# A change to a kernel

A Trainium2 kernel in raw Bass. Each change is traced through the code before it is run; then its result is given, and at the end why.

## The inputs

The reference program's inputs, by name, type and shape:

~~~text
x: float32 [4, 32, 32, 768]
L0_conv_Wqkv: float32 [768, 2304]
L0_conv_Wproj: float32 [768, 768]
L0_conv_bproj: float32 [768]
L0_conv_rel_pos_h: float32 [63, 64]
L0_conv_rel_pos_w: float32 [63, 64]
L1_conv_qkv_w: float32 [768, 2304]
L1_conv_qkv_b: float32 [2304]
L1_conv_proj_w: float32 [768, 768]
L1_conv_proj_b: float32 [768]
L1_conv_rel_pos_h: float32 [95, 64]
L1_conv_rel_pos_w: float32 [95, 64]
~~~

## The kernel

This version passes the check below. Parts that the changes do not touch are left out, as marked.

~~~python
from contextlib import ExitStack
import concourse.bass as bass
from concourse import mybir
F32 = mybir.dt.float32
F32R = mybir.dt.float32r
ALU = mybir.AluOpType
ACT = mybir.ActivationFunctionType
AX_X = mybir.AxisListType.X
P = 128
LAYERS, B, HW, C = 2, 4, 32, 768
S = HW * HW
HEADS, HD = 12, 64
PAIRS = HEADS // 2
CT = C // P
TT = S // P
GROUPS = 32
HALF = 512
WC = 256
QKV_CHUNKS, PROJ_CHUNKS = 3 * C // WC, C // WC
CHUNKS = QKV_CHUNKS + PROJ_CHUNKS
OFFS = 2 * HW - 1
SCALE = HD ** -0.5
EPS = 1e-5
STEPS = 8
AHEAD = 2
ORDER = ["SSV2V", "SSV3V", "SS4VV", "S5SVV", "6SSVV7", "SSVRV", "VVSS0", "SSVV1"]
TAKES = [[2], [3], [4, 5], [6], [7], [], [0], [1]]
RECIPS = 2 * 16 * (PAIRS - 1) + 16
REL_BANKS = (0, 1, 2, 3, 6, 7)
V_PLACE = (0, 1, 2, 3, 0, 3)
ROW_AT = 5
def two_layers(nc, x, wqkv, wproj, qk_bias, v_bias, proj_bias, rel, code, ident, member, member_t,
               state):
    with ExitStack() as ctx:
        def sb(name, shape, dt=F32):
            return ctx.enter_context(nc.sbuf_tensor(name, shape, dt))
        def sem(name):
            return ctx.enter_context(nc.semaphore(name))
        sums_dram = nc.dram_tensor("sums_scratch", (LAYERS * B, HEADS, S), F32, kind="Internal").ap()
        recips_dram = nc.dram_tensor("recips_scratch", (LAYERS * B, HEADS, S), F32, kind="Internal").ap()
        qa = [sb("q_even", [P, CT, S]), sb("q_odd", [P, CT, S])]
        xT = qa[0]
        attn = qa[0]
# ... lines 44 to 46 left out
        resid = v32
# ... lines 48 to 50 left out
        xin = qa[1][:, :, :].rearrange("p m s -> p (m s)").rearrange("p (t c) -> p t c", t=TT)
        sumrow = sb("sumrow", [P, S])
# ... lines 53 to 73 left out
        def windows(e, kind, first, count):
            base = tab[own[e], kind, first:first + 1]
            return bass.AP(tensor=base.tensor, offset=base.offset, ap=[list(base.ap[0]), [1, count], [1, HW]])
        R = sb("R", [P, 18 * S], F32R)
        def rtile(i):
            return R[:, i * S:(i + 1) * S]
# ... lines 80 to 85 left out
        def wsplit(slot, low):
            o = (0 if slot else 15 * S) + low * CT * WC
            return R[:, o:o + CT * WC].rearrange("p (k n) -> p k n", k=CT)
        own = [slice(0, HD), slice(HD, P)]
        other = [slice(HD, P), slice(0, HD)]
        first_other = [HD, 0]
        ps = ctx.enter_context(nc.psum_tensor("ps", [P, 8, HALF], F32))
        def D(i):
            return ps[:, 2 * i:2 * i + 2, :].rearrange("p a n -> p (a n)")
        consts = sem("consts")
        small = sem("small")
        rowb_loaded = sem("rowb_loaded")
        x_loaded = sem("x_loaded")
        resid_loaded = sem("resid_loaded")
        copied = sem("copied")
        w_loaded = [sem("w_loaded0"), sem("w_loaded1")]
        primed = sem("primed")
        gate = sem("gate")
        tab_zero = sem("tab_zero")
        tab_ready = sem("tab_ready")
        tr_done = sem("tr_done")
        xt_ready = sem("xt_ready")
        stat_ready = sem("stat_ready")
        aggr_ready = sem("aggr_ready")
        norm_pe = sem("norm_pe")
# ... lines 111 to 121 left out
        rel_act = sem("rel_act")
        rel_dve = sem("rel_dve")
# ... lines 124 to 141 left out
        pv_done = sem("pv_done")
        out_taken = sem("out_taken")
        sum_taken = sem("sum_taken")
        sum_stored = [sem("sum_stored0"), sem("sum_stored1")]
# ... lines 146 to 157 left out
        y_evac = sem("y_evac")
        stored = sem("stored")
        block = ctx.enter_context(nc.Block())
        def rel_out(op, ps, dst, r, base, on_act):
            at = 2 * (r % (HW // 2))
            by_row = r < HW // 2
            q = base + (0 if by_row else HW)
            grid = dst[q:q + HW, :, :].rearrange("p m (h w) -> p m h w", h=HW)
            if by_row:
                out = grid[:, :, at:at + 2, :].rearrange("p m a w -> p a m w")
            else:
                out = grid[:, :, :, at:at + 2].rearrange("p m h a -> p a m h")
            in_ = ps[q:q + HW, REL_BANKS[r % len(REL_BANKS)], 0:2 * CT * HW].rearrange("p (a m w) -> p a m w", a=2, m=CT)
            return op(out, in_, ACT.Copy) if on_act else op(out, in_)
        @block.sync
        def _(sp):
            for dst, src in ((idt, ident), (codes, code), (memb, member), (membt, member_t)):
                sp.dma_start(dst[tuple([slice(None)] * len(dst.shape))], src).then_inc(consts, 16)
            sp.dma_start(xin, x[0].rearrange("(t p) c -> p t c", p=P)).then_inc(x_loaded, 16)
            def load_chunk(n, layer, j):
                sp.wait_ge(ws_ready, CHUNKS * n + j + 1)
                sp.sem_inc(gate, 1)
                w, c0 = (wqkv, j * WC) if j < QKV_CHUNKS else (wproj, (j - QKV_CHUNKS) * WC)
                src = w[bass.ds(layer, 1), :, c0:c0 + WC].rearrange("a (k p) n -> p (a k) n", p=P)
                sp.dma_start(wraw[:, j % 2, :, :], src).then_inc(w_loaded[j % 2], 16)
            load_chunk(0, 0, 0)
            load_chunk(0, 0, 1)
            sp.dma_start(state[0:B], x).then_inc(copied, 16)
            with sp.Fori(0, LAYERS * B) as lb:
                layer = lb // B
                sp.dma_start(tab[:, :, :], rel[bass.ds(layer, 1)].rearrange("a p r n -> p (a r) n")).then_inc(small, 16)
                sp.dma_start(qkb[:, :], qk_bias[bass.ds(layer, 1)].rearrange("a p m -> p (a m)")).then_inc(small, 16)
                sp.dma_start(rowb[:, :], v_bias[bass.ds(layer, 1)].to_broadcast([P, C])).then_inc(rowb_loaded, 16)
                for j in range(2, QKV_CHUNKS):
                    load_chunk(lb, layer, j)
                sp.wait_ge(v_evac, CT * (lb + 1))
                sp.sem_inc(gate, 1)
                sp.dma_start(rowb[:, :], proj_bias[bass.ds(layer, 1)].to_broadcast([P, C])).then_inc(rowb_loaded, 16)
                load_chunk(lb, layer, QKV_CHUNKS)
                load_chunk(lb, layer, QKV_CHUNKS + 1)
                with sp.Fori(0, PAIRS - 1) as p:
                    for e in range(2):
                        sp.wait_ge(sum_taken, 2 * (2 * (PAIRS * lb + p) + e) + 4)
                        sp.sem_inc(gate, 1)
                        r = first_other[e]
                        sp.dma_start(sums_dram[bass.ds(lb, 1), bass.ds(2 * p + e, 1), :].rearrange("a h s -> (a h) s"),
                                     sumrow[r:r + 1, :]).then_inc(sum_stored[e], 16)
                    for e in range(2):
                        sp.wait_ge(sum_stored[e], 16 * ((PAIRS - e) * lb + p) + 32)
                        sp.sem_inc(gate, 1)
                    sp.dma_start(rs[:, :], sums_dram[bass.ds(lb, 1), bass.ds(2 * p, 2)].rearrange("a h s -> (a h s)").rearrange("(p n) -> p n", p=P)).then_inc(rs_loaded, 16)
                    sp.wait_ge(rs_ready, PAIRS * lb + p + 1)
                    sp.sem_inc(gate, 1)
                    sp.dma_start(recips_dram[bass.ds(lb, 1), bass.ds(2 * p, 2)].rearrange("a h s -> (a h s)").rearrange("(p n) -> p n", p=P), rs[:, :]).then_inc(rs_stored, 16)
                    sp.wait_ge(rs_stored, 16 * (PAIRS * lb + p + 1))
                    sp.sem_inc(gate, 1)
                    for e in range(2):
                        src = recips_dram[bass.ds(lb, 1), bass.ds(2 * p + e, 1), :].rearrange("a h s -> (a h) s").to_broadcast([HD, S])
                        sp.dma_start(recip[own[e], bass.ds(p, 1), :].rearrange("p a s -> p (a s)"), src).then_inc(recip_loaded, 16)
                h = HEADS - 2
                sp.wait_ge(sum_taken, 2 * (HEADS * lb + h) + 4)
                sp.sem_inc(gate, 1)
                sp.dma_start(sums_dram[bass.ds(lb, 1), h], sumrow[HD:HD + 1, :]).then_inc(sum_stored[0], 16)
                sp.wait_ge(sum_stored[0], 16 * PAIRS * (lb + 1) + 16)
                sp.sem_inc(gate, 1)
                sp.dma_start(rs[:, 0:S // P], sums_dram[bass.ds(lb, 1), h].rearrange("a s -> (a s)").rearrange("(p n) -> p n", p=P)).then_inc(rs_loaded, 16)
                sp.wait_ge(rs_ready, PAIRS * (lb + 1))
                sp.sem_inc(gate, 1)
                sp.dma_start(recips_dram[bass.ds(lb, 1), h].rearrange("a s -> (a s)").rearrange("(p n) -> p n", p=P), rs[:, 0:S // P]).then_inc(rs_stored, 16)
                sp.wait_ge(rs_stored, 16 * PAIRS * (lb + 1))
                sp.sem_inc(gate, 1)
                sp.dma_start(sumrow[own[0], :], recips_dram[bass.ds(lb, 1), h].to_broadcast([HD, S])).then_inc(recip_loaded, 16)
                load_chunk(lb, layer, QKV_CHUNKS + 2)
                following = (lb + 1) % (LAYERS * B) // B
                load_chunk(lb + 1, following, 0)
                load_chunk(lb + 1, following, 1)
                sp.wait_ge(y_evac, CT * (lb + 1) + 2)
                sp.sem_inc(gate, 1)
                sp.dma_start(state[bass.ds(lb + B, 1)].rearrange("a (t p) c -> p (a t) c", p=P), resid[:, :, :]).then_inc(stored, 16)
            sp.wait_ge(stored, 16 * LAYERS * B + 16)
            sp.sem_inc(gate, 1)
        @block.tensor
        def _(pe):
            def three(out, a, b, first, last):
                pe.matmul(out, a[0], b[0], start=first, stop=False)
                pe.matmul(out, a[0], b[1], start=False, stop=False)
                return pe.matmul(out, a[1], b[0], start=False, stop=last)
            def transposed_weights_tile(slot, m, dst, image):
                cols = slice(m * P, (m + 1) * P)
                for half in range(2):
                    toks = slice(half * HALF, (half + 1) * HALF)
                    for k in range(CT):
                        if image is not None and half == 0:
                            pe.wait_ge(xs_ready, CT * image + k + 1)
                        last = three(dst[:, toks], (wsplit(slot, 0)[:, k, cols], wsplit(slot, 1)[:, k, cols]),
                                     (xh[k][:, toks], xl[k][:, toks]), k == 0, k == CT - 1)
                return last
            def token_group(slot, half, k, dst):
                for i in range(4):
                    toks = slice((4 * half + i) * P, (4 * half + i + 1) * P)
                    last = three(dst[:, i * WC:(i + 1) * WC], (xh[k][:, toks], xl[k][:, toks]),
                                 (wsplit(slot, 0)[:, k, :], wsplit(slot, 1)[:, k, :]),
                                 k == 0 and i % 2 == 0, k == CT - 1 and i % 2 == 1)
                return last
            def max_tile(e, n, j, first=False):
                if j == 0:
                    pe.wait_ge(qh_ready, n + 1)
# ... lines 265 to 276 left out
            def max_row(e, n):
                pe.wait_ge(max_taken, STEPS * (n + 1))
                pe.matmul(ps[0:TT, 4, 0:P], nmax[:, e, :], idt[:, :], start=True, stop=True).then_inc(row_done, 1)
            def scores(e, n, u, s, i, guarded=True):
                if i == 0 and u == 0:
                    pe.wait_ge(low_ready, 2 * (n + 1))
# ... lines 283 to 295 left out
            def values(e, n, u, s, i):
                half = u // 4
                if i == 0:
                    if u == 0:
                        pe.wait_ge(v0_ready, n + 1)
                    if u % 4 == 0:
                        pe.wait_ge(out_taken, 2 * n + half + 1)
                        pe.wait_ge(sum_taken, 2 * n + half + 1)
                    pe.wait_ge(lo_ready, s + 3)
                out = ps[:, 6 + half, :]
# ... lines 306 to 310 left out
                if i == 1:
                    last.then_inc(pv_done, 1)
            def pair(g, last_pair):
                for t in range(2 * STEPS):
                    e, u = t // STEPS, t % STEPS
                    n, s = 2 * g + e, 2 * STEPS * g + t
                    ahead = 2 if u > ROW_AT else 1
                    parts = {"S": 0, "V": 0}
                    for what in ORDER[u]:
                        if what == "V":
                            values(e, n, u, s, parts["V"])
                        elif what == "S":
                            if not (last_pair and t + AHEAD >= 2 * STEPS):
                                scores((t + AHEAD) // STEPS % 2, 2 * g + (t + AHEAD) // STEPS, (t + AHEAD) % STEPS,
                                       s + AHEAD, parts["S"])
                        elif last_pair and e + ahead > 1:
                            continue
                        elif what == "R":
                            max_row(1 - e, n + 1)
                        else:
                            max_tile((e + ahead) % 2, n + ahead, int(what))
                        if what in parts:
                            parts[what] += 1
            def transposes(n, c, after_attention=True):
                if c == 0:
                    pe.wait_ge(x_loaded, 16 * (n + 1))
                if c == 1 and after_attention:
                    pe.wait_ge(out_taken, 2 * HEADS * n + 2)
                    pe.wait_ge(sum_taken, 2 * HEADS * n + 2)
                if c >= 2:
                    pe.wait_ge(xt_ready, CT * n + c - 1)
                for t in range(TT):
                    last = pe.transpose(D(2 + c % 2)[:, t * P:(t + 1) * P], xin[:, t, c * P:(c + 1) * P], idt[:, :])
                last.then_inc(tr_done, 1)
            def group_sums(n, value):
                if value == 0:
                    pe.wait_ge(xt_ready, CT * (n + 1))
                    pe.wait_ge(aggr_ready, CT * (n + 1))
                else:
                    pe.wait_ge(norm_dve, 7 * n + 5)
                for c in range(CT):
                    moving = cvar[:, c:c + 1] if value else mv[:, c, 0:1]
                    last = pe.matmul(ps[0:GROUPS, 4 + 2 * value, 0:1], memb[:, c, :], moving, start=(c == 0), stop=(c == CT - 1))
                last.then_inc(norm_pe, 1)
            def group_spread(n, value):
                if value == 0:
                    pe.wait_ge(norm_dve, 7 * n + 1)
                else:
                    pe.wait_ge(norm_pool, n + 1)
                for c in range(CT):
                    last = pe.matmul(ps[:, 5 + 2 * value, c:c + 1], membt[:, c, :], gstat[:, 2 * value:2 * value + 1], start=True, stop=True)
                last.then_inc(norm_pe, 1)
# ... lines 363 to 368 left out
            with pe.Fori(0, LAYERS * B) as lb:
                def qk_tile(m):
                    if m % 2 == 0:
                        pe.wait_ge(ws_ready, CHUNKS * lb + m // 2 + 3)
                    last = transposed_weights_tile(m // 2 % 2, m % 2, D(m % 4), lb if m == 0 else None)
                    last.then_inc(mt_done, 1)
                for m in range(CT):
                    if m < 2:
                        pe.wait_ge(y_evac, CT * lb + m + 1)
                    if m >= 4:
                        pe.wait_ge(mt_act, CT * lb + m - 3)
# ... lines 380 to 388 left out
                for r in range(HW):
                    if r >= len(REL_BANKS):
                        pe.wait_ge(rel_act, HW * lb + r - len(REL_BANKS) + 1)
                        pe.wait_ge(rel_dve, HW * lb + r - len(REL_BANKS) + 1)
                    for i in range(2):
                        at = 2 * (r % (HW // 2)) + i
                        back = HW - 1 - at
                        if r < HW // 2:
                            moving, table = grid[:, :, at, :], by_row[:, back, :]
                        else:
                            moving, table = grid[:, :, :, at], by_col[back // 24][:, back % 24, :]
                        M = table.shape[-1]
                        last = pe.matmul(ps[0:M, REL_BANKS[r % len(REL_BANKS)], i * CT * HW:(i + 1) * CT * HW].rearrange("p (m w) -> p m w", m=CT),
                                         table, moving, start=True, stop=True)
                    last.then_inc(rel_done, 1)
                pe.wait_ge(rel_act, HW * (lb + 1))
                pe.wait_ge(rel_dve, HW * (lb + 1))
                for m in range(CT + 1, 2 * CT):
                    if m >= CT + 4:
                        pe.wait_ge(mt_dve, 3 * CT * lb + 2 * CT + m - CT - 3)
                    qk_tile(m)
                n0 = HEADS * lb
                for j in range(CT, QKV_CHUNKS):
                    pe.wait_ge(ws_ready, CHUNKS * lb + j + 3)
                    for half in range(2):
                        d = 2 * (j - CT) + half
                        if d < 4:
                            pe.wait_ge(mt_dve, 3 * CT * lb + 3 * CT - 3 + d)
                        else:
                            pe.wait_ge(v_evac, CT * lb + (1 if d == 4 else 4))
                        for k in range(CT):
                            last = token_group(j % 2, half, k, D(V_PLACE[d]))
# ... lines 421 to 432 left out
                for u in range(AHEAD):
                    for i in range(2):
                        scores(0, n0, u, None, i, guarded=False)
                        if u == 1:
                            max_tile(1, n0 + 1, i)
                pe.wait_ge(v_evac, CT * (lb + 1))
                pe.sem_inc(gate, 1)
                with pe.Fori(0, PAIRS - 1) as p:
                    pair(PAIRS * lb + p, False)
                pair(PAIRS * lb + PAIRS - 1, True)
                pe.wait_ge(probs_ready, 4 * STEPS * PAIRS * (lb + 1))
                n = lb + 1
                between = {(0, 1): lambda: transposes(n, 0), (0, 5): lambda: transposes(n, 1),
                           (1, 1): lambda: transposes(n, 2), (1, 3): lambda: transposes(n, 3),
                           (1, 5): lambda: transposes(n, 4), (2, 1): lambda: transposes(n, 5),
                           (2, 4): lambda: group_sums(n, 0), (3, 0): lambda: group_spread(n, 0),
                           (3, 2): lambda: group_sums(n, 1), (3, 5): lambda: group_spread(n, 1)}
                for d in range(CT):
                    j, half = QKV_CHUNKS + d // 2, d % 2
                    if half == 0:
                        pe.wait_ge(ws_ready, CHUNKS * lb + j + 3)
                    if d >= 2:
                        pe.wait_ge(y_evac, CT * lb + d + 1)
                    for k in range(CT):
                        if d == 0 and k == 0:
                            pe.wait_ge(al_pool, 2 * (lb + 1))
                        if d == 0 and k >= 2:
# ... lines 460 to 470 left out
        def _(act):
            def copy(out, in_):
                return act.activation(out, in_, ACT.Copy)
            def w_high(n, j):
                act.wait_ge(w_loaded[j % 2], 16 * (CHUNKS // 2 * n + j // 2 + 1))
                copy(wsplit(j % 2, 0), wraw[:, j % 2, :, :]).then_inc(wh_ready, 1)
            def x_out(n, c):
                act.wait_ge(tr_done, CT * n + c + 1)
                copy(xT[:, c, :], D(2 + c % 2)).then_inc(xt_ready, 1)
            def key_high(e, pr):
                copy(Kh[e][own[e], :], k32[own[e], bass.ds(pr, 1), :].rearrange("p a s -> p (a s)")).then_inc(kh_ready, 1)
            def query_copy(e, pr):
                copy(Q3[e][own[e], :], qa[e][own[e], bass.ds(pr, 1), :].rearrange("p a s -> p (a s)")).then_inc(q3_ready, 1)
            def split_v(e, pr):
                copy(V1[e][:, :, own[e]], v32[:, :, bass.ds(pr * P + e * HD, HD)]).then_inc(v1_ready, 1)
            def exps(u, s):
                act.wait_ge(sc_done, s + 1)
                act.wait_ge(lo_ready, s + 1)
                act.activation(p32[:, u % 2, :], D(u % 2), ACT.Exp).then_inc(probs_ready, 1)
                act.wait_ge(pv_done, s + 1)
                act.activation(Ph[u % 2], D(u % 2), ACT.Exp).then_inc(probs_ready, 1)
            def out_half(e, pr, s, half):
                act.wait_ge(pv_done, s + 3)
                copy(attn[own[e], bass.ds(pr, 1), half * HALF:(half + 1) * HALF].rearrange("p a s -> p (a s)"),
                     ps[own[e], 6 + half, :]).then_inc(out_taken, 1)
            def attn_high(c, toks=slice(None)):
                copy(xh[c][:, toks], attn[:, c, toks]).then_inc(ah_ready, 1)
            def x_high(n, k):
                act.wait_ge(xn_ready, CT * n + k + 1)
                copy(xh[k], xT[:, k, :]).then_inc(xh_ready, 1)
            def pair(lb, p, last_pair):
                g = PAIRS * lb + p
                for t in range(2 * STEPS):
                    e, u = t // STEPS, t % STEPS
                    n, s = 2 * g + e, 2 * STEPS * g + t
                    if not (last_pair and t + AHEAD >= 2 * STEPS):
                        exps((t + AHEAD) % STEPS, s + AHEAD)
                    if u % 4 == 3 and not (last_pair and e == 1):
                        out_half(e, p, s, u // 4)
                    if u == 1 and not (last_pair and e == 1):
                        act.wait_ge(pv_done, STEPS * n + 2)
                        split_v(1 - e, p + e)
                    if u == ROW_AT and not last_pair:
                        act.wait_ge(sc_done, STEPS * (n + 1))
                        key_high(e, p + 1)
                    if u == 2 and not (last_pair and e == 1):
                        act.wait_ge(sc_done, STEPS * n)
                        query_copy(1 - e, p + e)
                    if last_pair and t == 3:
                        act.wait_ge(q3_ready, HEADS * (lb + 1))
                        act.wait_ge(low_ready, 2 * HEADS * (lb + 1))
                        act.wait_ge(copied, 16)
                        act.dma_start(xin, state[bass.ds(lb + 1, 1)].rearrange("a (t p) c -> p (a t) c", p=P)).then_inc(x_loaded, 16)
                        act.wait_ge(v0_ready, HEADS * (lb + 1))
                        act.dma_start(resid[:, :, :], state[bass.ds(lb, 1)].rearrange("a (t p) c -> p (a t) c", p=P)).then_inc(resid_loaded, 16)
                    if last_pair and t == 7:
                        act.wait_ge(sc_done, STEPS * (n + 1))
                        act.wait_ge(an_ready, PAIRS * lb + 4)
                        attn_high(0)
                    if last_pair and t == 10:
                        w_high(lb, QKV_CHUNKS)
                    if last_pair and t == 9:
                        act.wait_ge(pv_done, STEPS * n + 2)
                        attn_high(1)
                    if last_pair and t in (14, 15):
                        act.wait_ge(sc_done, STEPS * (n + 1))
                        if t == 15:
                            act.wait_ge(an_ready, PAIRS * lb + 5)
                        attn_high(t - 12)
# ... lines 540 to 544 left out
            with act.Fori(0, LAYERS * B) as lb:
                act.wait_ge(y_dead, CT * lb + 1)
                w_high(lb, 1)
                act.wait_ge(small, 32 * (lb + 1))
                act.wait_ge(tab_zero, 2 * (lb + 1))
                for e, at_row, at_col in ((0, 64, 96), (1, 0, 32)):
                    for dst, at, first in ((by_row, at_row, 0), (by_col[0], at_col, 0), (by_col[1], at_col, 24)):
                        kind, count = int(dst is not by_row), dst.shape[1]
                        copy(dst[own[e], :, at:at + HW], windows(e, kind, first, count)).then_inc(tab_ready, 1)
                for m in range(CT):
                    act.wait_ge(mt_done, 2 * CT * lb + m + 1)
                    if m == 0:
                        act.wait_ge(stored, 16 * lb + 16)
                    act.activation(qT[:, m, :], D(m % 4), ACT.Identity, bias=qkb[:, m:m + 1]).then_inc(mt_act, 1)
                    if m % 2:
                        w_high(lb, m // 2 + 2)
                for r in range(HW):
                    act.wait_ge(rel_done, HW * lb + r + 1)
                    rel_out(act.activation, ps, qa[1], r, 0, True).then_inc(rel_act, 1)
                for m in range(CT + 1, 2 * CT, 2):
                    act.wait_ge(mt_done, 2 * CT * lb + m + 1)
                    w_high(lb, m // 2 + 2)
                act.wait_ge(v_done, 5 * lb + 2)
                w_high(lb, QKV_CHUNKS - 1)
                act.wait_ge(v_done, 5 * lb + 4)
                copy(Kh[0][other[0], :], codes[HD:P, :])
                key_high(0, 0)
                act.wait_ge(v_dead, CT * lb + 1)
# ... lines 573 to 582 left out
                attn_high(4)
                act.wait_ge(pv_done, 2 * STEPS * PAIRS * (lb + 1) + 2)
                act.wait_ge(an_ready, PAIRS * (lb + 1))
                act.wait_ge(out_taken, 2 * HEADS * (lb + 1) + 1)
# ... lines 587 to 604 left out
        def _(dve):
            for ring, free in ((ws_ready, 2), (lo_ready, 2), (pv_done, 2), (out_taken, 2), (sum_taken, 2),
                               (y_dead, 1), (y_evac, 2), (stored, 16), (sum_stored[0], 16), (sum_stored[1], 16)):
                dve.sem_inc(ring, free)
            def max_take(e, n, j, first=False):
                dve.wait_ge(max_done, STEPS * n + j + 1)
                dve.tensor_reduce(nmax[:, e, j:j + 1], D(1) if first and j % 2 else D(2), AX_X, ALU.max, negate=True).then_inc(max_taken, 1)
            def low(u, s):
                dve.wait_ge(probs_ready, 2 * (s + 1))
                dve.wait_ge(pv_done, s + 1)
                dve.tensor_tensor(Pl[u % 2], p32[:, u % 2, :], Ph[u % 2], ALU.subtract).then_inc(lo_ready, 1)
            def query_high(e, pr):
                dve.tensor_copy(Qh[e], qa[e][:, bass.ds(pr, 1), :].rearrange("p a s -> p (a s)")).then_inc(qh_ready, 1)
            def row(e, n):
                dve.wait_ge(row_done, n + 1)
                r = first_other[e]
                dve.tensor_tensor(Q3[e][r:r + TT, :].rearrange("p (t q) -> p t q", t=TT),
                                  ps[0:TT, 4:5, 0:P].to_broadcast([TT, TT, P]),
                                  codes[0:TT, :].rearrange("p (t q) -> p t q", t=TT), ALU.mult).then_inc(row_ready, 1)
            def sum_half(e, g, s, half):
                dve.wait_ge(pv_done, s + 3)
                if half == 0:
                    dve.wait_ge(sum_stored[e], 16 * g + 16)
                r = first_other[e]
                dve.tensor_copy(sumrow[r:r + 1, half * HALF:(half + 1) * HALF], ps[r:r + 1, 6 + half, :]).then_inc(sum_taken, 1)
            def invert_row(lb, a, b, last=False):
                e = 1
                half = a // HALF
                inverse = dve.reciprocal(sumrow[own[e], a:b], ps[other[e], 6 + half, a - half * HALF:b - half * HALF])
                if last:
                    inverse.then_inc(sum_taken, 1)
            def norm_half(lb, half):
                e = 1
                cols = slice(half * HALF, (half + 1) * HALF)
                dve.wait_ge(sum_taken, 2 * HEADS * (lb + 1) + half + 1)
                dve.tensor_tensor(attn[own[e], PAIRS - 1, cols], ps[own[e], 6 + half, :], sumrow[own[e], cols],
                                  ALU.mult).then_inc(out_taken, 1)
            def attn_low(lb, c, count, toks=slice(None)):
                dve.wait_ge(ah_ready, 7 * lb + count)
                dve.tensor_tensor(xl[c][:, toks], attn[:, c, toks], xh[c][:, toks], ALU.subtract).then_inc(al_dve, 1)
            def recips(lb, count, cols):
                dve.wait_ge(rs_loaded, 16 * (PAIRS * lb + count))
                dve.reciprocal(rs[:, cols], rs[:, cols]).then_inc(rs_ready, 1)
            def pair(lb, p, last_pair, first_pair=False):
                g = PAIRS * lb + p
                for t in range(2 * STEPS):
                    e, u = t // STEPS, t % STEPS
                    n, s = 2 * g + e, 2 * STEPS * g + t
                    if u == ROW_AT and e == 0 and first_pair:
                        dve.wait_ge(fill_done, 4 * lb + 1)
                    if u == ROW_AT and not (last_pair and e == 1):
                        row(1 - e, n + 1)
                    if u == ROW_AT and not last_pair:
                        dve.wait_ge(sc_done, STEPS * (n + 1))
                        query_high(e, p + 1)
                    ahead = 2 if u > ROW_AT else 1
                    if not (last_pair and e + ahead > 1):
                        for j in TAKES[u]:
                            max_take((e + ahead) % 2, n + ahead, j)
                    if last_pair and t == 12:
                        dve.wait_ge(pv_done, s + 2)
                        dve.wait_ge(sum_stored[0], 16 * PAIRS * (lb + 1) + 16)
                        for i in range(2):
                            a = i * HALF // 4
                            invert_row(lb, a, a + HALF // 4)
                    if u == 6 and not (last_pair and e == 1):
                        sum_half(e, (PAIRS - e) * lb + p, s - 3, 0)
                    if not (last_pair and t + AHEAD >= 2 * STEPS):
                        low((t + AHEAD) % STEPS, s + AHEAD)
                    if u == 7 and not (last_pair and e == 1):
                        sum_half(e, (PAIRS - e) * lb + p, s, 1)
                    if t == 4 and not first_pair:
                        recips(lb, p, slice(None))
                    if last_pair and t == 11:
                        recips(lb, PAIRS, slice(0, S // P))
                    if last_pair and t == 13:
                        for i in range(2, 4):
                            invert_row(lb, i * HALF // 4, (i + 1) * HALF // 4, last=i == 3)
                        norm_half(lb, 0)
                    if last_pair and t == 15:
                        attn_low(lb, 2, 3)
            def x_stats(n, c):
                dve.wait_ge(xt_ready, CT * n + c + 1)
                for half in range(2):
                    dve.bn_stats(stats[:, c, 6 * half:6 * half + 6], xT[:, c, half * HALF:(half + 1) * HALF]).then_inc(stat_ready, 1)
            def x_aggregate(n):
                dve.wait_ge(stat_ready, 2 * CT * (n + 1))
                dve.sem_inc(gate, 1)
                for c in range(CT):
                    dve.bn_aggr(mv[:, c, :], stats[:, c, :]).then_inc(aggr_ready, 1)
            def means_in(n):
                dve.wait_ge(norm_pe, 4 * n + 1)
                dve.tensor_copy(gstat[:, 0:1], ps[0:GROUPS, 4, 0:1]).then_inc(norm_dve, 1)
            def deviations(n):
                dve.wait_ge(norm_pe, 4 * n + 2)
                dve.tensor_copy(cmean[:, :], ps[:, 5, 0:CT]).then_inc(norm_dve, 1)
                dve.wait_ge(norm_dve, 7 * n + 2)
                dve.tensor_tensor(dev[:, :], mv[:, :, 0], cmean[:, :], ALU.subtract).then_inc(norm_dve, 1)
                dve.wait_ge(norm_dve, 7 * n + 3)
                dve.tensor_tensor(dev2[:, :], dev[:, :], dev[:, :], ALU.mult).then_inc(norm_dve, 1)
                dve.wait_ge(norm_dve, 7 * n + 4)
                dve.tensor_tensor(cvar[:, :], dev2[:, :], mv[:, :, 1], ALU.add).then_inc(norm_dve, 1)
            def variances_in(n):
                dve.wait_ge(norm_pe, 4 * n + 3)
                dve.tensor_scalar(gstat[:, 1:2], ps[0:GROUPS, 6, 0:1], EPS, None, ALU.add).then_inc(norm_dve, 1)
            def normalise(n):
                dve.wait_ge(norm_pe, 4 * n + 4)
                dve.tensor_copy(crstd[:, :], ps[:, 7, 0:CT]).then_inc(norm_dve, 1)
                dve.wait_ge(norm_dve, 7 * (n + 1))
                for c in range(CT):
                    dve.tensor_scalar(xT[:, c, :], xT[:, c, :], cmean[:, c:c + 1], crstd[:, c:c + 1],
                                      ALU.subtract, ALU.mult).then_inc(xn_ready, 1)
            def x_low(n, k):
                dve.wait_ge(xh_ready, CT * n + k + 1)
                dve.tensor_tensor(xl[k], xT[:, k, :], xh[k], ALU.subtract).then_inc(xs_ready, 1)
            def y_out(lb, d):
                if d < CT - 1:
                    dve.wait_ge(y_done, (CT - 1) * lb + d + 1)
                else:
                    dve.wait_ge(y_dead, CT * (lb + 1) + 1)
                t0, cols = d % 2 * 4, slice(d // 2 * WC, (d // 2 + 1) * WC)
                out = resid[:, t0:t0 + 4, cols]
                dve.tensor_tensor(out, D(d % 2).rearrange("p (t n) -> p t n", t=4), out, ALU.add).then_inc(y_evac, 1)
            for c in range(CT):
                x_stats(0, c)
# ... lines 730 to 736 left out
            with dve.Fori(0, LAYERS * B) as lb:
# ... lines 738 to 745 left out
                for r in range(HW):
                    dve.wait_ge(rel_done, HW * lb + r + 1)
                    rel_out(dve.tensor_copy, ps, qa[0], r, HD, False).then_inc(rel_dve, 1)
                for m in range(CT):
                    dve.wait_ge(mt_done, 2 * CT * lb + CT + m + 1)
# ... lines 751 to 753 left out
                def v_out(d):
                    if d < CT - 1:
                        dve.wait_ge(v_done, (CT - 1) * lb + d + 1)
                    else:
                        dve.wait_ge(v_dead, CT * (lb + 1))
                    t0, cols = d % 2 * 4, slice(d // 2 * WC, (d // 2 + 1) * WC)
                    bias = rowb[:, cols].rearrange("p (a n) -> p a n", a=1).to_broadcast([P, 4, WC])
                    dve.tensor_tensor(v32[:, t0:t0 + 4, cols], D(V_PLACE[d]).rearrange("p (t n) -> p t n", t=4), bias,
                                      ALU.add).then_inc(v_evac, 1)
# ... lines 763 to 771 left out
                def fill(tile, value):
                    dve.memset(tile.bitcast(F32), value).then_inc(fill_dve, 1)
# ... lines 774 to 778 left out
                dve.wait_ge(v_dead, CT * lb + 2)
                fill(V1[0][:, :, other[0]], 1.0)
                fill(V0[0][:, :, other[0]], 0.0)
                dve.wait_ge(v_dead, CT * lb + 3)
                dve.tensor_copy(Kh[1][other[1], :], codes[HD:P, :]).then_inc(code_ready, 1)
                query_high(1, 0)
                v_out(5)
                max_take(1, n0 + 1, 0)
                low(0, 2 * STEPS * PAIRS * lb)
                max_take(1, n0 + 1, 1)
                low(1, 2 * STEPS * PAIRS * lb + 1)
                pair(lb, 0, False, first_pair=True)
                with dve.Fori(0, PAIRS - 2) as i:
                    pair(lb, i + 1, False)
                pair(lb, PAIRS - 1, True)
                attn_low(lb, 3, 4)
                dve.wait_ge(pv_done, 2 * STEPS * PAIRS * (lb + 1) + 2)
                attn_low(lb, 4, 5)
                attn_low(lb, 5, 6, slice(0, HALF))
                invert_row(lb, HALF, S, last=True)
                norm_half(lb, 1)
                n = lb + 1
                attn_low(lb, 5, 7, slice(HALF, S))
                x_stats(n, 0)
                dve.wait_ge(xb_ready, TT // 2 * (2 * lb + 1))
                y_out(lb, 0)
                for c in range(1, 4):
                    x_stats(n, c)
                dve.wait_ge(xb_ready, TT * (lb + 1))
                y_out(lb, 1)
                for c in range(4, CT):
                    x_stats(n, c)
                x_aggregate(n)
                y_out(lb, 2)
                means_in(n)
                deviations(n)
                variances_in(n)
                y_out(lb, 3)
                normalise(n)
                y_out(lb, 4)
                for k in range(CT):
                    x_low(n, k)
                y_out(lb, 5)
        @block.gpsimd
        def _(pool):
            pool.memset(gstat[:, 3:4], -0.5).then_inc(primed, 1)
            pool.wait_ge(primed, 1)
            def w_low(lb, j):
                pool.wait_ge(wh_ready, CHUNKS * lb + j + 1)
                pool.tensor_tensor(wsplit(j % 2, 1), wraw[:, j % 2, :, :], wsplit(j % 2, 0), ALU.subtract).then_inc(ws_ready, 1)
            def split_qk(e, pr, n, v_tiles=None):
                pool.wait_ge(qh_ready, n + 1)
                pool.tensor_tensor(Ql[e], qa[e][:, bass.ds(pr, 1), :].rearrange("p a s -> p (a s)"), Qh[e],
                                   ALU.subtract).then_inc(low_ready, 1)
                pool.wait_ge(kh_ready, n + 1)
                if v_tiles is not None:
                    pool.wait_ge(v_dead, v_tiles)
                pool.wait_ge(low_ready, 2 * n + 1)
                pool.tensor_tensor(K3[e][own[e], :], k32[own[e], bass.ds(pr, 1), :].rearrange("p a s -> p (a s)"),
                                   Kh[e][own[e], :], ALU.subtract).then_inc(low_ready, 1)
                pool.wait_ge(low_ready, 2 * (n + 1))
                pool.sem_inc(gate, 1)
            def split_v(e, pr, n):
                pool.wait_ge(v1_ready, n + 1)
                pool.tensor_tensor(V0[e][:, :, own[e]], v32[:, :, bass.ds(pr * P + e * HD, HD)], V1[e][:, :, own[e]],
                                   ALU.subtract).then_inc(v0_ready, 1)
            def inverse_deviation(n):
                pool.wait_ge(norm_dve, 7 * n + 6)
                pool.tensor_tensor(gstat[:, 2:3], gstat[:, 1:2], gstat[:, 3:4], ALU.pow).then_inc(norm_pool, 1)
                pool.wait_ge(norm_pool, n + 1)
                pool.sem_inc(gate, 1)
            def fill(tile, value):
                pool.memset(tile.bitcast(F32), value).then_inc(fill_done, 1)
            def normalise(lb, p):
                pool.wait_ge(recip_loaded, RECIPS * lb + 32 * (p + 1))
                pool.wait_ge(out_taken, 2 * HEADS * lb + 4 * (p + 1) + 2)
                tile = attn[:, bass.ds(p, 1), :].rearrange("p a s -> p (a s)")
                pool.tensor_tensor(tile, tile, recip[:, bass.ds(p, 1), :].rearrange("p a s -> p (a s)"), ALU.mult).then_inc(an_ready, 1)
            def attn_low(lb, c):
                pool.wait_ge(ah_ready, 7 * lb + c + 1)
                pool.tensor_tensor(xl[c], attn[:, c, :], xh[c], ALU.subtract).then_inc(al_pool, 1)
            def splits(lb, p, previous):
                for e in range(2):
                    n = HEADS * lb + 2 * p + e
                    split_v(1 - e, p + e, n + 1)
                    split_qk(e, p + 1, n + 2)
                    if previous is not None and e == 0:
                        normalise(lb, previous)
            w_low(0, 0)
            inverse_deviation(0)
            with pool.Fori(0, LAYERS * B) as lb:
                pool.wait_ge(y_dead, CT * lb + 1)
                pool.sem_inc(gate, 1)
                pool.memset(k32_flat, 0.0).then_inc(tab_zero, 1)
                pool.memset(sumrow[:, :], 0.0).then_inc(tab_zero, 1)
                for j in range(1, QKV_CHUNKS):
                    w_low(lb, j)
# ... lines 876 to 895 left out
                tile = attn[own[0], PAIRS - 1, :]
                pool.tensor_tensor(tile, tile, sumrow[own[0], :], ALU.mult).then_inc(an_ready, 1)
                pool.wait_ge(resid_loaded, 16 * (lb + 1))
                pool.wait_ge(rowb_loaded, 32 * (lb + 1))
                for t in range(TT):
                    pool.tensor_tensor(resid[:, t, :], resid[:, t, :], rowb[:, :], ALU.add).then_inc(xb_ready, 1)
                w_low(lb, QKV_CHUNKS + 1)
                w_low(lb, QKV_CHUNKS + 2)
                inverse_deviation(lb + 1)
                w_low(lb + 1, 0)
def kernel(x, L0_conv_Wqkv, L0_conv_Wproj, L0_conv_bproj, L0_conv_rel_pos_h, L0_conv_rel_pos_w,
# ... lines 907 to 910 left out
    def f(a):
        return np.asarray(a)
# ... lines 913 to 938 left out
    ins = [nc.dram_tensor(f"in_{k}", a.shape, mybir.dt.from_np(a.dtype), kind="ExternalInput").ap() for k, a in arrays.items()]
    out = nc.dram_tensor("state", ((LAYERS + 1) * B, S, C), F32, kind="ExternalOutput").ap()
# ... lines 941 to 944 left out
~~~

## The check

Each version is built for the chip and then run in the instruction-level simulator with its race detector on. The run must end, and the outputs must be finite and agree with the reference within bounds. A version can fail by a data race, a semaphore race, a deadlock, NaN or inf, wrong values, a read of memory that it has not written, or a refusal by the build. The simulator fills memory that was never written with NaN and refuses most reads of bytes that still belong to an earlier tile.

## Change 1, to the kernel above

~~~diff
--- before.py
+++ after.py
@@ -21,6 +21,7 @@
 OFFS = 2 * HW - 1
 SCALE = HD ** -0.5
 EPS = 1e-5
+FIRST_PIECES = 3
 STEPS = 8
 AHEAD = 2
 ORDER = ["SSV2V", "SSV3V", "SS4VV", "S5SVV", "6SSVV7", "SSVRV", "VVSS0", "SSVV1"]
@@ -173,7 +174,9 @@
         def _(sp):
             for dst, src in ((idt, ident), (codes, code), (memb, member), (membt, member_t)):
                 sp.dma_start(dst[tuple([slice(None)] * len(dst.shape))], src).then_inc(consts, 16)
-            sp.dma_start(xin, x[0].rearrange("(t p) c -> p t c", p=P)).then_inc(x_loaded, 16)
+            for j in range(FIRST_PIECES):
+                cols = slice(j * C // FIRST_PIECES, (j + 1) * C // FIRST_PIECES)
+                sp.dma_start(xin[:, :, cols], x[0, :, cols].rearrange("(t p) c -> p t c", p=P)).then_inc(x_loaded, 16)
             def load_chunk(n, layer, j):
                 sp.wait_ge(ws_ready, CHUNKS * n + j + 1)
                 sp.sem_inc(gate, 1)
@@ -231,10 +234,13 @@
                 following = (lb + 1) % (LAYERS * B) // B
                 load_chunk(lb + 1, following, 0)
                 load_chunk(lb + 1, following, 1)
-                sp.wait_ge(y_evac, CT * (lb + 1) + 2)
-                sp.sem_inc(gate, 1)
-                sp.dma_start(state[bass.ds(lb + B, 1)].rearrange("a (t p) c -> p (a t) c", p=P), resid[:, :, :]).then_inc(stored, 16)
-            sp.wait_ge(stored, 16 * LAYERS * B + 16)
+                for j in range(PROJ_CHUNKS):
+                    sp.wait_ge(y_evac, CT * lb + 2 * j + 4)
+                    sp.sem_inc(gate, 1)
+                    cols = slice(j * WC, (j + 1) * WC)
+                    sp.dma_start(state[bass.ds(lb + B, 1), :, cols].rearrange("a (t p) c -> p (a t) c", p=P),
+                                 resid[:, :, cols]).then_inc(stored, 16)
+            sp.wait_ge(stored, 16 * PROJ_CHUNKS * LAYERS * B + 16)
             sp.sem_inc(gate, 1)
         @block.tensor
         def _(pe):
@@ -332,8 +338,10 @@
                         if what in parts:
                             parts[what] += 1
             def transposes(n, c, after_attention=True):
-                if c == 0:
-                    pe.wait_ge(x_loaded, 16 * (n + 1))
+                if after_attention and c == 0:
+                    pe.wait_ge(x_loaded, 16 * (n + FIRST_PIECES))
+                if not after_attention and c % 2 == 0:
+                    pe.wait_ge(x_loaded, 16 * (c * FIRST_PIECES // CT + 1))
                 if c == 1 and after_attention:
                     pe.wait_ge(out_taken, 2 * HEADS * n + 2)
                     pe.wait_ge(sum_taken, 2 * HEADS * n + 2)
@@ -401,9 +409,11 @@
                         last = pe.matmul(ps[0:M, REL_BANKS[r % len(REL_BANKS)], i * CT * HW:(i + 1) * CT * HW].rearrange("p (m w) -> p m w", m=CT),
                                          table, moving, start=True, stop=True)
                     last.then_inc(rel_done, 1)
-                pe.wait_ge(rel_act, HW * (lb + 1))
-                pe.wait_ge(rel_dve, HW * (lb + 1))
                 for m in range(CT + 1, 2 * CT):
+                    if m <= CT + 2:
+                        left = HW - 2 if m == CT + 1 else HW
+                        pe.wait_ge(rel_act, HW * lb + left)
+                        pe.wait_ge(rel_dve, HW * lb + left)
                     if m >= CT + 4:
                         pe.wait_ge(mt_dve, 3 * CT * lb + 2 * CT + m - CT - 3)
                     qk_tile(m)
@@ -442,9 +452,9 @@
                 pair(PAIRS * lb + PAIRS - 1, True)
                 pe.wait_ge(probs_ready, 4 * STEPS * PAIRS * (lb + 1))
                 n = lb + 1
-                between = {(0, 1): lambda: transposes(n, 0), (0, 5): lambda: transposes(n, 1),
-                           (1, 1): lambda: transposes(n, 2), (1, 3): lambda: transposes(n, 3),
-                           (1, 5): lambda: transposes(n, 4), (2, 1): lambda: transposes(n, 5),
+                between = {(0, 3): lambda: transposes(n, 0), (1, 2): lambda: transposes(n, 1),
+                           (1, 3): lambda: transposes(n, 2), (1, 4): lambda: transposes(n, 3),
+                           (1, 5): lambda: transposes(n, 4), (2, 0): lambda: transposes(n, 5),
                            (2, 4): lambda: group_sums(n, 0), (3, 0): lambda: group_spread(n, 0),
                            (3, 2): lambda: group_sums(n, 1), (3, 5): lambda: group_spread(n, 1)}
                 for d in range(CT):
@@ -554,7 +564,7 @@
                 for m in range(CT):
                     act.wait_ge(mt_done, 2 * CT * lb + m + 1)
                     if m == 0:
-                        act.wait_ge(stored, 16 * lb + 16)
+                        act.wait_ge(stored, 16 * PROJ_CHUNKS * lb + 16)
                     act.activation(qT[:, m, :], D(m % 4), ACT.Identity, bias=qkb[:, m:m + 1]).then_inc(mt_act, 1)
                     if m % 2:
                         w_high(lb, m // 2 + 2)
@@ -627,17 +637,11 @@
                     dve.wait_ge(sum_stored[e], 16 * g + 16)
                 r = first_other[e]
                 dve.tensor_copy(sumrow[r:r + 1, half * HALF:(half + 1) * HALF], ps[r:r + 1, 6 + half, :]).then_inc(sum_taken, 1)
-            def invert_row(lb, a, b, last=False):
-                e = 1
-                half = a // HALF
-                inverse = dve.reciprocal(sumrow[own[e], a:b], ps[other[e], 6 + half, a - half * HALF:b - half * HALF])
-                if last:
-                    inverse.then_inc(sum_taken, 1)
             def norm_half(lb, half):
-                e = 1
                 cols = slice(half * HALF, (half + 1) * HALF)
+                dve.reciprocal(sumrow[own[1], cols], ps[other[1], 6 + half, :]).then_inc(sum_taken, 1)
                 dve.wait_ge(sum_taken, 2 * HEADS * (lb + 1) + half + 1)
-                dve.tensor_tensor(attn[own[e], PAIRS - 1, cols], ps[own[e], 6 + half, :], sumrow[own[e], cols],
+                dve.tensor_tensor(attn[own[1], PAIRS - 1, cols], ps[own[1], 6 + half, :], sumrow[own[1], cols],
                                   ALU.mult).then_inc(out_taken, 1)
             def attn_low(lb, c, count, toks=slice(None)):
                 dve.wait_ge(ah_ready, 7 * lb + count)
@@ -661,12 +665,6 @@
                     if not (last_pair and e + ahead > 1):
                         for j in TAKES[u]:
                             max_take((e + ahead) % 2, n + ahead, j)
-                    if last_pair and t == 12:
-                        dve.wait_ge(pv_done, s + 2)
-                        dve.wait_ge(sum_stored[0], 16 * PAIRS * (lb + 1) + 16)
-                        for i in range(2):
-                            a = i * HALF // 4
-                            invert_row(lb, a, a + HALF // 4)
                     if u == 6 and not (last_pair and e == 1):
                         sum_half(e, (PAIRS - e) * lb + p, s - 3, 0)
                     if not (last_pair and t + AHEAD >= 2 * STEPS):
@@ -677,12 +675,8 @@
                         recips(lb, p, slice(None))
                     if last_pair and t == 11:
                         recips(lb, PAIRS, slice(0, S // P))
-                    if last_pair and t == 13:
-                        for i in range(2, 4):
-                            invert_row(lb, i * HALF // 4, (i + 1) * HALF // 4, last=i == 3)
-                        norm_half(lb, 0)
-                    if last_pair and t == 15:
-                        attn_low(lb, 2, 3)
+                    if last_pair and t in (14, 15):
+                        attn_low(lb, t - 12, t - 11)
             def x_stats(n, c):
                 dve.wait_ge(xt_ready, CT * n + c + 1)
                 for half in range(2):
@@ -791,11 +785,11 @@
                 with dve.Fori(0, PAIRS - 2) as i:
                     pair(lb, i + 1, False)
                 pair(lb, PAIRS - 1, True)
-                attn_low(lb, 3, 4)
                 dve.wait_ge(pv_done, 2 * STEPS * PAIRS * (lb + 1) + 2)
                 attn_low(lb, 4, 5)
+                dve.wait_ge(sum_stored[0], 16 * PAIRS * (lb + 1) + 16)
+                norm_half(lb, 0)
                 attn_low(lb, 5, 6, slice(0, HALF))
-                invert_row(lb, HALF, S, last=True)
                 norm_half(lb, 1)
                 n = lb + 1
                 attn_low(lb, 5, 7, slice(HALF, S))
@@ -816,9 +810,10 @@
                 y_out(lb, 3)
                 normalise(n)
                 y_out(lb, 4)
-                for k in range(CT):
+                for k in range(CT - 1):
                     x_low(n, k)
                 y_out(lb, 5)
+                x_low(n, CT - 1)
         @block.gpsimd
         def _(pool):
             pool.memset(gstat[:, 3:4], -0.5).then_inc(primed, 1)
~~~

### Trace

1. Hunks in order.
 - `FIRST_PIECES = 3` is added.
 - The first `xin` load becomes three DMAs, all incrementing `x_loaded`.
 - The store of `resid` becomes three column pieces on `stored`, gated by `y_evac`.
 - `transposes` gets new `x_loaded` thresholds.
 - The wait after the rel loop splits into 30 before m=7 and 32 before m=8.
 - `between` moves the transposes.
 - Act's `stored` threshold is scaled by `PROJ_CHUNKS`.
 - `invert_row` goes; `norm_half` does the whole reciprocal from PSUM bank 6 or 7 into `sumrow`.
 - `attn_low` for tiles 2 and 3 moves to t=14 and 15, and the `sum_stored[0]` and `pv_done` waits at t=12 go.
 - The last `x_low` follows `y_out(lb, 5)`.

2. Load pieces: shapes and final count. The pieces cover columns 0-255, 256-511 and 512-767. Tile c reads columns 128c to 128c+127, so tiles 0,1 use piece 0, tiles 2,3 piece 1 and tiles 4,5 piece 2. The thresholds `16 * (c * FIRST_PIECES // CT + 1)` give 16, 32, 48 for c = 0, 2, 4. For later images, `16 * (n + FIRST_PIECES)` at n=1 is 64 = 48 + 16 for the one Act load; at n=8 it is 176 = 48 + 128. The totals agree.

3. Are the intermediate thresholds sound? SP issues
`sp.dma_start(xin[:, :, cols], ...).then_inc(x_loaded, 16)` three times with no wait between them. All three are in flight on one semaphore. The Trainium skill's DMA page says each of up to 16 engines posts its own +1, that completion is not FIFO per issuing engine, and that with two DMAs in flight on one semaphore a wait for the first one's count can pass on the later one's increments. At c=0 PE needs 16, which may be made of, say, 15 increments of piece 0 and one of piece 1, or of a whole later piece. The transpose then reads columns 0-127 with piece 0 not fully landed. At c=2 the value 32 can likewise be reached by pieces 0 and 2. Only 48 identifies a complete set.

4. Could something else order those pieces? Between the issues there is no SP wait, and the pieces go to disjoint columns, so no data dependency exists. PE's only other wait for c=0 with `after_attention=False` would be in omitted lines near the first call; those cannot tie a given piece to the value 16 unless they cover all three pieces, which would make the new threshold pointless. The surrounding code treats such cases differently: `small` is awaited at 32 for both its DMAs, weight slots have `w_loaded[0]` and `w_loaded[1]`, and sums have `sum_stored[0]` and `sum_stored[1]`. The finding is a wait that different increments can meet.

5. Store pieces. `y_evac` starts at 2 by `dve.sem_inc`. For lb=0, j=0,1,2 wait for 4, 6, 8, that is, y_out 0-1, 0-3, 0-5. y_out(d) writes columns `d // 2`, halves of t by `d % 2`, so each pair completes one piece. y_out 2 writes other columns than store 0 reads. For lb=7 the last wait is 42 + 8 = 50 = 2 + 48.

6. Does `stored` have the same trouble? Act waits for 48·lb + 16; the initial 16 plus three stores per earlier image is exactly that. Stores of image lb need its y_out, which comes after Act's wait. So only the full total can meet it. The end waits for 400 = 16 + 384. This closes, unlike step 3.

7. Rel banks. r=28 and 29 use `REL_BANKS[4]`, `[5]`, banks 6 and 7; r=30 and 31 use banks 0 and 1. m=7 writes D(3), banks 6-7, after `rel_act` and `rel_dve` reach 32·lb + 30, so r up to 29 is evacuated by both engines. m=8 writes D(0) after 32·lb + 32. No bank is shared with a live reader.

8. `norm_half`. `dve.wait_ge(pv_done, ...+2)` now precedes it, so banks 6 and 7 are final. `sum_stored[0]` at 16·6·(lb+1)+16 precedes the write to `sumrow` rows 64-127, whose row 64 the SP store reads. `sum_taken` is 2 + 24·lb + 22 before it; the reciprocals bring 24(lb+1)+1 and then +2, matching the waits between reciprocal and multiply. The reciprocal reads PSUM partitions 0-63 and writes SBUF partitions 64-127 in one input, as the removed one did; DVE is allowed to read PSUM in fp32.

9. `attn_low` order. t=14 calls (2, 3) and t=15 calls (3, 4); Act has issued `attn_high` 0 at t=7, 1 at t=9, 2 at t=14 and 3 at t=15, so the counts match. Tile 4 needs `ah_ready` 5, and `attn_high(4)` precedes Act's wait on `out_taken` 24(lb+1)+1. Tile 5's first half needs that wait, met by `norm_half(lb, 0)` beforehand. No cycle is seen in printed lines; part of Act's tail is left out.

10. `between`. For d=0, c=0 is transposed at k=3; DVE's `x_stats(n, 0)` then precedes `y_out(lb, 0)`, which d=2 needs. c=1 to 4 fall in d=1, before d=2's wait. `x_stats` 1-3 precede `y_out` 1, which d=3 needs. c=5 falls at (2,0) after its wait for y_out 0. `x_aggregate` precedes `y_out` 2, and group sums at (2,4) need only aggregation. Tiles alternate D(2) and D(3), with `xt_ready` guarding reuse from c=2, and c=1 awaiting `out_taken`. This holds.

11. The last `x_low`. `y_out(lb, 5)` waits for `y_dead` CT·(lb+1)+1; the next image's m=0 needs all `xs_ready`, now after that evacuation. PE's projection does not wait for `x_low`, so no cycle appears. m=0 writes D(0), while y_out 5 reads D(1), and m=1 waits for it.

12. Weighing. Stores, banks and reordering hold in the printed lines. The three loads on one `x_loaded` do not: the first consumer, PE's wait for 16, can be met by increments of any piece, and it is met at kernel start. The stale data read would follow from it, but the wait itself is the earlier defect. A semaphore race is expected; the remaining doubt is whether the detector treats DMAs of one queue as completing in order.

Verdict before the run: it fails with a semaphore race (chance of passing: 13 in 100).

### Result

The version failed with a semaphore race.

~~~text
SemaphoreRace: PE (I-365) waits for semaphore $103 x_loaded >= 16, which can be met by SP (I-56) (incremented it to 16) and also by SP (I-58) (incremented it to 48): on hardware the wait may pass after either.
~~~

## Trying a fix

Step 3 found this fault. PE's I-365 is the c = 0 wait for `x_loaded` 16; SP's I-56 and I-58 are the first and third `xin` pieces, issued with no wait between them. Each piece needs its own semaphore; waiting for 48 would undo the piecewise start.

~~~diff
--- before.py
+++ after.py
@@ -98,4 +98,5 @@
         rowb_loaded = sem("rowb_loaded")
         x_loaded = sem("x_loaded")
+        x_first = [sem(f"x_first{j}") for j in range(FIRST_PIECES)]
         resid_loaded = sem("resid_loaded")
         copied = sem("copied")
@@ -177,5 +178,5 @@
             for j in range(FIRST_PIECES):
                 cols = slice(j * C // FIRST_PIECES, (j + 1) * C // FIRST_PIECES)
-                sp.dma_start(xin[:, :, cols], x[0, :, cols].rearrange("(t p) c -> p t c", p=P)).then_inc(x_loaded, 16)
+                sp.dma_start(xin[:, :, cols], x[0, :, cols].rearrange("(t p) c -> p t c", p=P)).then_inc(x_first[j], 16)
             def load_chunk(n, layer, j):
                 sp.wait_ge(ws_ready, CHUNKS * n + j + 1)
@@ -340,7 +341,7 @@
             def transposes(n, c, after_attention=True):
                 if after_attention and c == 0:
-                    pe.wait_ge(x_loaded, 16 * (n + FIRST_PIECES))
+                    pe.wait_ge(x_loaded, 16 * n)
                 if not after_attention and c % 2 == 0:
-                    pe.wait_ge(x_loaded, 16 * (c * FIRST_PIECES // CT + 1))
+                    pe.wait_ge(x_first[c * FIRST_PIECES // CT], 16)
                 if c == 1 and after_attention:
                     pe.wait_ge(out_taken, 2 * HEADS * n + 2)
~~~

Each first piece now has one DMA and one wait for 16, at c = 0, 2 and 4. `x_loaded` keeps only Act's loads, one per image, so 16·n is exact for n = 1 to 8. Three semaphores are added. The risks are a left-out line that counts `x_loaded`, and a second fault in the reordered tail that the early stop hid; the printed store, bank and `norm_half` counts close, so passing is likely. Chance of passing: 82 in 100.

The patched version passed the check.

The pass confirms the cure: the patched version, which was not run on a chip, waits on `x_first[c * FIRST_PIECES // CT]`, a semaphore that one DMA raises. The piecewise start stays, and nothing of the change is given up. `16 * n` is the Act load count. The moved stores, transposes and tail passed only together with the patch, so the run proves none of them alone. The printed lines show no further place to mend.

## Why change 1 failed

The deciding rule is in the Trainium skill's DMA page: completion is not FIFO per issuing engine, and DMAs in flight on one semaphore can fill each other's count. That page reports stale reads observed on trn2 from this pattern, so a chip run could transpose columns that have not landed; no chip run is shown here. Before the change, one DMA and a wait for its full count protected these lines.

The trace in hindsight. Step 3 decided it. Step 4 rested partly on left-out lines near the first call; the message bears out that nothing there orders the pieces.

The counts in step 8 hold on recount: 2 + 24·lb + 22 = 24(lb+1), which the two reciprocals raise to 24(lb+1)+1 and then +2.

The result settles the doubt in step 12 about one queue's DMAs: the checker does not take them as completing in order. The closed suspicions on stores, banks and reordering are consistent with the pass of the patched version, which keeps those lines.

To carry over. When one DMA is split into several on the same semaphore with no wait between them, check every wait below the full total; each piece awaited separately needs its own semaphore, or an order that puts the increments that the wait does not count after the wait or after the increments that it counts.
